# A change to a kernel

A Trainium2 kernel in Tile for eight cores. Each change is traced through the code before it is run; then its result is given, and at the end why.

## The inputs

From the reference program:

~~~python
kernel_name = 'mk_seq_postln_d1_jaxref_r8_f984d6'
_drawn_inputs = setup_float32
def setup_float32(seed: int=0):
    np.random.seed(seed)
    _w = jnp.asarray
    def _L0_attn_setup():
        import jax, jax.numpy as jnp
        import numpy as np
        B, T, C = (2, 256, 128)
        NH = 16
        HD = C // NH
        def build_alibi_bias(n_head, max_len):
            slopes = jnp.arange(1, n_head + 1, dtype=jnp.float32) / n_head
            ar = jnp.arange(max_len, dtype=jnp.float32)
            return slopes[:, None, None] * (ar[None, None, :] - ar[None, :, None])
        key = jax.random.key(0)
        ks = jax.random.split(key, 7)
        s = 0.02
        return {'x': jax.random.normal(ks[0], (B, T, C), dtype=jnp.float32), 'q_w': jax.random.normal(ks[1], (C, C), dtype=jnp.float32) * s, 'q_b': jnp.zeros((C,), dtype=jnp.float32), 'kv_w': jax.random.normal(ks[2], (C, 2 * C), dtype=jnp.float32) * s, 'kv_b': jnp.zeros((2 * C,), dtype=jnp.float32), 'o_w': jax.random.normal(ks[3], (C, C), dtype=jnp.float32) * s, 'o_b': jnp.zeros((C,), dtype=jnp.float32)}
    _L0_attn_in = _L0_attn_setup()
    def _L0_ffn_setup():
        import jax, jax.numpy as jnp
        import numpy as np
        TOP_K = 2
        def _ffn(x, gw, uw, dw):
            return jax.nn.silu(x @ gw.T) * (x @ uw.T) @ dw.T
        key = jax.random.key(0)
        ks = jax.random.split(key, 8)
        w = lambda k, shape: jax.random.normal(k, shape, jnp.float32) * 0.02
        return dict(x=jax.random.normal(ks[0], (4, 256, 128), jnp.float32), gate_w=w(ks[1], (8, 128)), expert_gate=w(ks[2], (8, 352, 128)), expert_up=w(ks[3], (8, 352, 128)), expert_down=w(ks[4], (8, 128, 352)), shared_gate=w(ks[5], (352, 128)), shared_up=w(ks[6], (352, 128)), shared_down=w(ks[7], (128, 352)))
    _L0_ffn_in = _L0_ffn_setup()
    _d = {'L0_attn_x': _L0_attn_in['x'], 'L0_attn_q_w': _L0_attn_in['q_w'], 'L0_attn_q_b': _L0_attn_in['q_b'], 'L0_attn_kv_w': _L0_attn_in['kv_w'], 'L0_attn_kv_b': _L0_attn_in['kv_b'], 'L0_attn_o_w': _L0_attn_in['o_w'], 'L0_attn_o_b': _L0_attn_in['o_b'], 'L0_ffn_gate_w': _L0_ffn_in['gate_w'], 'L0_ffn_expert_gate': _L0_ffn_in['expert_gate'], 'L0_ffn_expert_up': _L0_ffn_in['expert_up'], 'L0_ffn_expert_down': _L0_ffn_in['expert_down'], 'L0_ffn_shared_gate': _L0_ffn_in['shared_gate'], 'L0_ffn_shared_up': _L0_ffn_in['shared_up'], 'L0_ffn_shared_down': _L0_ffn_in['shared_down']}
    _x0 = _d['L0_attn_x']
    _d['L0_attn_x'] = jax.random.normal(jax.random.fold_in(jax.random.key(0), 1), (16, 512, 128), dtype=_x0.dtype)
    del _x0
    return _d
def setup_float32(seed=0):
    import zlib
    import numpy as np
    out = dict(_drawn_inputs(seed))
    spreads = {'L0_attn_q_b': (0.0, 0.8), 'L0_attn_kv_b': (0.0, 0.351), 'L0_attn_o_b': (0.0, 0.1)}
    factors = {'L0_attn_q_w': 8.0,
     'L0_ffn_gate_w': 8.0,
     'L0_ffn_expert_gate': 8.0,
     'L0_ffn_expert_up': 8.0,
     'L0_ffn_expert_down': 8.0,
     'L0_ffn_shared_gate': 5.908,
     'L0_ffn_shared_up': 5.853,
     'L0_ffn_shared_down': 5.877}
    for name, (base, spread) in spreads.items():
        noise = np.random.default_rng([zlib.crc32(name.encode()), seed]).standard_normal(out[name].shape)
        drawn = base * np.exp(spread * noise) if base else spread * noise
        out[name] = jnp.asarray(drawn.astype(out[name].dtype))
    for name, factor in factors.items():
        out[name] = (out[name] * factor).astype(out[name].dtype)
    return out
def setup_inputs():
    return {k: jnp.asarray(v).astype(jnp.bfloat16) for k, v in setup_float32(0).items()}
~~~

## The kernel

This version passes the check below.

~~~python
import ml_dtypes
import numpy as np
from concourse import mybir
F32 = mybir.dt.float32
BF16 = mybir.dt.bfloat16
ACT = mybir.ActivationFunctionType
ALU = mybir.AluOpType
AX = mybir.AxisListType
C = 128
NH = 16
HD = 8
E = 8
HID = 352
HT = [(0, 128), (128, 128), (256, 96)]
KR = 28
SCALE = float(1.0 / np.sqrt(8.0))
RB = ("core_a", "core_b", "hbm")
def input_shard_spec():
    return {"L0_attn_x": (RB, None, None)}
def _aug_tables():
    pos = np.arange(512)
    a, b, c = pos // 256, (pos // 16) % 16, pos % 16
    qa = np.zeros((128, 4, 512), np.float32)
    ka = np.zeros((128, 512), np.float32)
    for j in range(4):
        r = 32 * j + 8
        ka[r] = 256 * a
        ka[r + 1] = 16 * b + c
        ka[r + 2 : r + 5] = 1.0
        for s in range(1, 16):
            ka[r + 4 + s] = pos // 32 == s
            qa[r + 4 + s] = -30000.0 * (pos // 32 < s)
        for g in range(4):
            h = 4 * g + j + 1
            qa[r, g] = h / 16.0
            qa[r + 1, g] = h / 16.0
            qa[r + 2, g] = -16.0 * h * a
            qa[r + 3, g] = -1.0 * h * b
            qa[r + 4, g] = -h * c / 16.0
    return qa.astype(ml_dtypes.bfloat16), ka.astype(ml_dtypes.bfloat16)
def kernel(tc, ins, outs):
    nc = tc.nc
    x = ins["L0_attn_x"]
    out = outs[0]
    qa_np, ka_np = _aug_tables()
    qa_d = nc.inline_tensor(qa_np, name="qa_tab")
    ka_d = nc.inline_tensor(ka_np, name="ka_tab")
    id_d = nc.inline_tensor(np.eye(128).astype(ml_dtypes.bfloat16), name="id_tab")
    id32_d = nc.inline_tensor(np.eye(128, dtype=np.float32), name="id32_tab")
    with (
        tc.sbuf_pool(name="const", bufs=1) as cp,
        tc.sbuf_pool(name="work", bufs=1) as wp,
        tc.psum_pool(name="psum", bufs=1) as pp,
    ):
        def mm(shape, dt, name):
            return pp.tile(shape, dt, name=name, tag="mm", bufs=3)
        def acc(shape, name):
            return pp.tile(shape, F32, name=name, tag="acc", bufs=2)
        xtok = cp.tile([128, 8, C], BF16, name="xtok")
        xv = x.rearrange("b (t p) c -> p b t c", p=128)
        ident = cp.tile([128, 128], BF16, name="ident")
        nc.sync.dma_start(out=xtok[:, 0:4, :], in_=xv[:, 0])
        nc.scalar.dma_start(out=ident[:], in_=id_d[:, :])
        qw = cp.tile([C, C], BF16, name="qw")
        kvw = cp.tile([C, 2 * C], BF16, name="kvw")
        nc.scalar.dma_start(out=qw[:], in_=ins["L0_attn_q_w"][:, :])
        nc.sync.dma_start(out=kvw[:], in_=ins["L0_attn_kv_w"][:, :])
        qa = cp.tile([128, 4, 512], BF16, name="qa")
        ka = cp.tile([128, 512], BF16, name="ka")
        nc.scalar.dma_start(out=ka[:], in_=ka_d[:, :])
        nc.sync.dma_start(out=qa[:], in_=qa_d[:, :, :])
        nc.sync.dma_start(out=xtok[:, 4:8, :], in_=xv[:, 1])
        bq = cp.tile([128, 4], BF16, name="bq")
        bk = cp.tile([128, 4], BF16, name="bk")
        nc.gpsimd.memset(bq[:], 0.0)
        nc.gpsimd.memset(bk[:], 0.0)
        qbv = ins["L0_attn_q_b"].rearrange("(g j d) -> j d g", g=4, j=4)
        kbv = ins["L0_attn_kv_b"][0:C].rearrange("(g j d) -> j d g", g=4, j=4)
        for j in range(4):
            nc.gpsimd.dma_start(out=bq[32 * j : 32 * j + 8, :], in_=qbv[j])
            nc.gpsimd.dma_start(out=bk[32 * j : 32 * j + 8, :], in_=kbv[j])
        bv = cp.tile([128, C], BF16, name="bv")
        ob = cp.tile([128, C], BF16, name="ob")
        nc.gpsimd.dma_start(out=bv[:], in_=ins["L0_attn_kv_b"][C : 2 * C].unsqueeze(0).to_broadcast([128, C]))
        nc.gpsimd.dma_start(out=ob[:], in_=ins["L0_attn_o_b"][:].unsqueeze(0).to_broadcast([128, C]))
        ow = cp.tile([C, C], BF16, name="ow")
        nc.gpsimd.dma_start(out=ow[:], in_=ins["L0_attn_o_w"][:, :])
        ident32 = cp.tile([128, 128], F32, name="ident32")
        nc.gpsimd.dma_start(out=ident32[:], in_=id32_d[:, :])
        gwn = cp.tile([E, C], BF16, name="gwn")
        nc.gpsimd.dma_start(out=gwn[:], in_=ins["L0_ffn_gate_w"][:, :])
        gn = cp.tile([128, 9, 3, C], BF16, name="gn")
        un = cp.tile([128, 9, 3, C], BF16, name="un")
        dn = cp.tile([128, 9, HID], BF16, name="dn")
        for t, sh, ex in (
            (gn, "L0_ffn_shared_gate", "L0_ffn_expert_gate"),
            (un, "L0_ffn_shared_up", "L0_ffn_expert_up"),
        ):
            nc.sync.dma_start(out=t[:, 0, 0:2, :], in_=ins[sh][0:256, :].rearrange("(t p) c -> p t c", p=128))
            nc.sync.dma_start(out=t[:96, 0, 2, :], in_=ins[sh][256:352, :])
            for e0 in (0, 4):
                nc.sync.dma_start(
                    out=t[:, 1 + e0 : 5 + e0, 0, :],
                    in_=ins[ex][e0 : e0 + 4, 0:128, :].rearrange("e p c -> p e c"),
                )
                nc.sync.dma_start(
                    out=t[:, 1 + e0 : 5 + e0, 1, :],
                    in_=ins[ex][e0 : e0 + 4, 128:256, :].rearrange("e p c -> p e c"),
                )
                nc.sync.dma_start(
                    out=t[:96, 1 + e0 : 5 + e0, 2, :],
                    in_=ins[ex][e0 : e0 + 4, 256:352, :].rearrange("e p c -> p e c"),
                )
        nc.sync.dma_start(out=dn[:, 0, :], in_=ins["L0_ffn_shared_down"][:, :])
        nc.sync.dma_start(out=dn[:, 1:9, :], in_=ins["L0_ffn_expert_down"].rearrange("e c h -> c e h"))
        wqe = cp.tile([C, 4, 4, 32], BF16, name="wqe")
        wke = cp.tile([C, 4, 4, 32], BF16, name="wke")
        nc.vector.memset(wqe[:], 0.0)
        nc.vector.memset(wke[:], 0.0)
        nc.vector.tensor_copy(wqe[:, :, :, 0:8], qw[:].rearrange("c (g j d) -> c g j d", g=4, j=4))
        nc.vector.tensor_copy(wke[:, :, :, 0:8], kvw[:, 0:C].rearrange("c (g j d) -> c g j d", g=4, j=4))
        bqs = cp.tile([128, 4], F32, name="bqs")
        bkf = cp.tile([128, 4], F32, name="bkf")
        nc.gpsimd.tensor_scalar_mul(bqs[:], bq[:], SCALE)
        nc.gpsimd.tensor_copy(bkf[:], bk[:])
        augq = cp.tile([128, 4, 512], F32, name="augq")
        augk = cp.tile([128, 4, 512], F32, name="augk")
        for g in range(4):
            nc.scalar.activation(augk[:, g, :], ka[:], ACT.Identity, bias=bkf[:, g : g + 1])
            nc.gpsimd.tensor_scalar(augq[:, g, :], qa[:, g, :], bqs[:, g : g + 1], None, ALU.add)
        xb = cp.tile([128, 8, C], F32, name="xb")
        vp = cp.tile([128, 8, NH, 9], BF16, name="vp")
        nc.gpsimd.memset(vp[:, :, :, 8:9], 1.0)
        gwt = cp.tile([C, E], F32, name="gwt")
        nhalf = cp.tile([128, 4], F32, name="nhalf")
        nc.gpsimd.memset(nhalf[:], -0.5)
        xT = cp.tile([C, 1024], BF16, name="xT")
        qT = cp.tile([128, 2, 4, 512], BF16, name="qT")
        kT = cp.tile([128, 2, 4, 512], BF16, name="kT")
        for b in range(2):
            pt = mm([128, 2048], BF16, "pt")
            for t in range(4):
                nc.tensor.transpose(pt[:, 128 * t : 128 * t + 128], xtok[:, 4 * b + t, :], ident[:])
            nc.vector.tensor_copy(xT[:, 512 * b : 512 * b + 512], pt[:, 0:512])
            xs = xT[:, 512 * b : 512 * b + 512]
            for g in range(4):
                pq = mm([128, 2, 512], F32, "pq")
                nc.tensor.matmul(pq[:, 0, :], wqe[:, g].rearrange("c j r -> c (j r)"), xs, start=True, stop=True)
                nc.tensor.matmul(pq[:, 1, :], wke[:, g].rearrange("c j r -> c (j r)"), xs, start=True, stop=True)
                nc.vector.scalar_tensor_tensor(qT[:, b, g, :], pq[:, 0, :], SCALE, augq[:, g, :], ALU.mult, ALU.add)
                nc.vector.tensor_tensor(kT[:, b, g, :], pq[:, 1, :], augk[:, g, :], ALU.add)
                if g == 0:
                    pv = mm([128, 4, 256], F32, "pv")
                    for t in range(4):
                        nc.tensor.matmul(pv[:, t, 0:128], xs[:, 128 * t : 128 * t + 128], kvw[:, C : 2 * C], start=True, stop=True)
                    nc.vector.tensor_tensor(
                        vp[:, 4 * b : 4 * b + 4, :, 0:8],
                        pv[:, :, 0:128].rearrange("p t (h d) -> p t h d", d=8),
                        bv[:].rearrange("p (h d) -> p h d", d=8).unsqueeze(1).to_broadcast([128, 4, NH, 8]),
                        ALU.add,
                    )
            nc.gpsimd.tensor_tensor(
                xb[:, 4 * b : 4 * b + 4, :], xtok[:, 4 * b : 4 * b + 4, :], ob[:].unsqueeze(1).to_broadcast([128, 4, C]), ALU.add
            )
        x1 = cp.tile([128, 8, C], F32, name="x1")
        x1T = cp.tile([C, 1024], BF16, name="x1T")
        x1T32 = cp.tile([C, 1024], F32, name="x1T32")
        ytok = cp.tile([128, 8, C], BF16, name="ytok")
        pairs = [(0, 1), (4, 5), (8, 9), (12, 13), (2, 3), (6, 7), (10, 11), (14, 15)]
        def smm(ps_ap, b, h, j, q0, q1):
            g, r = h // 4, 32 * (h % 4)
            nc.tensor.matmul(
                ps_ap,
                kT[r : r + KR, b, g, 128 * j : 128 * j + 128],
                qT[r : r + KR, b, g, q0:q1],
                start=True,
                stop=True,
            )
        def mask(ap):
            nc.gpsimd.affine_select(
                out=ap, in_=ap, pattern=[[0, ap.shape[1]], [1, 128]], compare_op=ALU.is_ge, fill=0.0, base=0, channel_multiplier=-1
            )
        def attention(b):
            accs = [acc([128, 2, NH, 16], f"pvacc{k}") for k in range(2)]
            first = [True, True]
            def pvmm(p_ap, h, j, i):
                k = i // 2
                nc.tensor.matmul(
                    accs[k][:, i % 2, h, 0:9],
                    p_ap,
                    vp[:, 4 * b + j, h, :],
                    start=first[k],
                    stop=(j == i),
                    skip_group_check=True,
                )
                first[k] = False
            for half in range(4):
                prs = pairs[2 * half : 2 * half + 2]
                for pr in prs:
                    s = mm([128, 2, 512], F32, "s_a")
                    for n, h in enumerate(pr):
                        smm(s[:, n, :], b, h, 0, 0, 512)
                    p = wp.tile([128, 2, 512], BF16, name="p_a", tag="p", bufs=6)
                    nc.scalar.activation(p[:], s[:], ACT.Exp)
                    mask(p[:, :, 0:128])
                    for n, h in enumerate(pr):
                        for i in range(4):
                            pvmm(p[:, n, 128 * i : 128 * i + 128], h, 0, i)
                    s = mm([128, 2, 512], F32, "s_b")
                    for n, h in enumerate(pr):
                        smm(s[:, n, 0:384], b, h, 1, 128, 512)
                        smm(s[:, n, 384:512], b, h, 3, 384, 512)
                    p = wp.tile([128, 2, 512], BF16, name="p_b", tag="p", bufs=6)
                    nc.scalar.activation(p[:], s[:], ACT.Exp)
                    mask(p[:, :, 0:128])
                    mask(p[:, :, 384:512])
                    for n, h in enumerate(pr):
                        for i in range(1, 4):
                            pvmm(p[:, n, 128 * (i - 1) : 128 * i], h, 1, i)
                        pvmm(p[:, n, 384:512], h, 3, 3)
                s = mm([128, 2, 2, 256], F32, "s_c")
                for n in range(2):
                    for m, pr in enumerate(prs):
                        smm(s[:, n, m, :], b, pr[n], 2, 256, 512)
                p = wp.tile([128, 2, 2, 256], BF16, name="p_c", tag="p", bufs=6)
                nc.scalar.activation(p[:], s[:], ACT.Exp)
                pm = p[:].rearrange("p n m q -> p (n m) q")
                mask(pm[:, :, 0:128])
                for n in range(2):
                    for m, pr in enumerate(prs):
                        for i in (2, 3):
                            pvmm(p[:, n, m, 128 * (i - 2) : 128 * (i - 1)], pr[n], 2, i)
            for k in range(2):
                rc = wp.tile([128, 2, NH, 1], F32, name="rc", tag="rc", bufs=2)
                nc.vector.reciprocal(rc[:], accs[k][:, :, :, 8:9])
                nc.vector.tensor_tensor(
                    ytok[:, 4 * b + 2 * k : 4 * b + 2 * k + 2, :].rearrange("p t (h d) -> p t h d", d=8),
                    accs[k][:, :, :, 0:8],
                    rc[:].to_broadcast([128, 2, NH, 8]),
                    ALU.mult,
                )
        def layernorm(z, dst, t0):
            st = wp.tile([128, 4, 6], F32, name="st", tag="st", bufs=2)
            mv = wp.tile([128, 4, 2], F32, name="mv", tag="mv", bufs=2)
            ve = wp.tile([128, 4], F32, name="ve", tag="ve", bufs=2)
            rs = wp.tile([128, 4], F32, name="rs", tag="rs", bufs=2)
            for t in range(4):
                nc.vector.bn_stats(st[:, t, :], z[:, t, :])
                nc.vector.bn_aggr(mv[:, t, :], st[:, t, :])
            nc.gpsimd.tensor_scalar(ve[:], mv[:, :, 1], 1e-5, None, ALU.add)
            nc.gpsimd.tensor_tensor(rs[:], ve[:], nhalf[:], ALU.pow)
            for t in range(4):
                nc.vector.tensor_scalar(dst[:, t0 + t, :], z[:, t, :], mv[:, t, 0:1], rs[:, t : t + 1], ALU.subtract, ALU.mult)
        xe = cp.tile([C, 9, 1024], BF16, name="xe")
        def post(b):
            pt = mm([128, 2048], BF16, "pty")
            for t in range(4):
                nc.tensor.transpose(pt[:, 128 * t : 128 * t + 128], ytok[:, 4 * b + t, :], ident[:])
            yT = wp.tile([C, 512], BF16, name="yT", tag="yT", bufs=2)
            nc.vector.tensor_copy(yT[:], pt[:, 0:512])
            po = mm([128, 2, 512], F32, "po")
            for t in range(4):
                nc.tensor.matmul(po[:, 0, 128 * t : 128 * t + 128], yT[:, 128 * t : 128 * t + 128], ow[:], start=True, stop=True)
            z = wp.tile([128, 4, C], F32, name="z", tag="z", bufs=2)
            nc.vector.tensor_tensor(z[:], po[:, 0, :].rearrange("p (t c) -> p t c", c=C), xb[:, 4 * b : 4 * b + 4, :], ALU.add)
            layernorm(z, x1, 4 * b)
            pt1 = mm([128, 1024], F32, "pt1")
            for t in range(4):
                nc.tensor.transpose(pt1[:, 128 * t : 128 * t + 128], x1[:, 4 * b + t, :], ident32[:])
            sl = slice(512 * b, 512 * b + 512)
            nc.vector.tensor_copy(x1T[:, sl], pt1[:, 0:512])
            nc.vector.tensor_copy(x1T32[:, sl], pt1[:, 0:512])
            pl = mm([128, 4, 256], F32, "pl")
            for t in range(4):
                nc.tensor.matmul(
                    pl[:, t, 0:E], x1T32[:, 512 * b + 128 * t : 512 * b + 128 * t + 128], gwt[:], start=True, stop=True
                )
            lg = wp.tile([128, 4, E], F32, name="lg", tag="lg", bufs=2)
            nc.vector.tensor_copy(lg[:], pl[:, :, 0:E])
            m8 = wp.tile([128, 4, 8], F32, name="m8", tag="m8", bufs=2)
            for t in range(4):
                nc.vector.max(m8[:, t, :], lg[:, t, :])
            d = wp.tile([128, 4, E], F32, name="d", tag="d", bufs=2)
            nc.vector.tensor_tensor(d[:], lg[:], m8[:, :, 0:1].to_broadcast([128, 4, E]), ALU.subtract)
            msk = wp.tile([128, 4, E], F32, name="msk", tag="msk", bufs=2)
            nc.vector.tensor_tensor(msk[:], lg[:], m8[:, :, 1:2].to_broadcast([128, 4, E]), ALU.is_ge)
            ex = wp.tile([128, 4, E], F32, name="ex", tag="ex", bufs=2)
            nc.scalar.activation(ex[:], d[:], ACT.Exp)
            em = wp.tile([128, 4, E], F32, name="em", tag="em", bufs=2)
            nc.vector.tensor_tensor(em[:], ex[:], msk[:], ALU.mult)
            sa = wp.tile([128, 4, 1], F32, name="sa", tag="sa", bufs=2)
            sm = wp.tile([128, 4, 1], F32, name="sm", tag="sm", bufs=2)
            nc.vector.tensor_reduce(sa[:], ex[:], AX.X, ALU.add)
            nc.vector.tensor_reduce(sm[:], em[:], AX.X, ALU.add)
            dn_ = wp.tile([128, 4, 1], F32, name="dn_", tag="dn_", bufs=2)
            nc.vector.scalar_tensor_tensor(dn_[:], sa[:], 1e-20, sm[:], ALU.mult, ALU.add)
            nc.vector.reciprocal(dn_[:], dn_[:])
            w = wp.tile([128, 4, E], BF16, name="w", tag="w", bufs=2)
            nc.vector.tensor_tensor(w[:], em[:], dn_[:].to_broadcast([128, 4, E]), ALU.mult)
            for e2 in range(4):
                pw = mm([128, 2, 512], F32, "pw")
                for n in range(2):
                    e = 2 * e2 + n
                    for t in range(4):
                        nc.tensor.matmul(
                            pw[:, n, 128 * t : 128 * t + 128],
                            w[:, t, e : e + 1].to_broadcast([128, 128]),
                            ident[:],
                            start=True,
                            stop=True,
                        )
                nc.vector.tensor_tensor(
                    xe[:, 1 + 2 * e2 : 3 + 2 * e2, sl], pw[:], x1T[:, sl].unsqueeze(1).to_broadcast([128, 2, 512]), ALU.mult
                )
        gT = cp.tile([C, 9, HID], BF16, name="gT")
        uT = cp.tile([C, 9, HID], BF16, name="uT")
        dT = cp.tile([128, 9, 3, C], BF16, name="dT")
        def weights():
            pg = mm([128, 2048], BF16, "pgw")
            nc.tensor.transpose(pg[:, 0:E], gwn[:], ident[0:E, 0:E])
            nc.vector.tensor_copy(gwt[:], pg[:, 0:E])
            k = 0
            for e in range(9):
                for n, dst in ((gn, gT), (un, uT)):
                    pt = mm([128, 2048], BF16, "ptw")
                    for t, (h0, hn) in enumerate(HT):
                        nc.tensor.transpose(pt[:, h0 : h0 + hn], n[:hn, e, t, :], ident[:hn, :hn])
                    nc.vector.tensor_copy(dst[:, e, :], pt[:, 0:HID])
                pt = mm([128, 2048], BF16, "ptw")
                for t, (h0, hn) in enumerate(HT):
                    nc.tensor.transpose(pt[:hn, 128 * t : 128 * t + 128], dn[:, e, h0 : h0 + hn], ident[:])
                nc.vector.tensor_copy(dT[:, e, 0:2, :], pt[:, 0:256].rearrange("p (t c) -> p t c", c=C))
                nc.vector.tensor_copy(dT[:96, e, 2, :], pt[:96, 256:384])
        fin = cp.tile([128, 8, C], BF16, name="fin")
        def ffn(b):
            sl = slice(512 * b, 512 * b + 512)
            a = acc([128, 4, C], "ffnacc")
            for e in range(9):
                for t, (h0, hn) in enumerate(HT):
                    gu = mm([128, 2, 512], F32, "gu")
                    nc.tensor.matmul(gu[:hn, 0, :], gT[:, e, h0 : h0 + hn], x1T[:, sl], start=True, stop=True)
                    nc.tensor.matmul(
                        gu[:hn, 1, :], uT[:, e, h0 : h0 + hn], x1T[:, sl] if e == 0 else xe[:, e, sl], start=True, stop=True
                    )
                    sg = wp.tile([128, 512], BF16, name="sg", tag="sg", bufs=3)
                    nc.scalar.activation(sg[:hn], gu[:hn, 0, :], ACT.Silu)
                    h = wp.tile([128, 512], BF16, name="h", tag="h", bufs=3)
                    nc.vector.tensor_tensor(h[:hn], sg[:hn], gu[:hn, 1, :], ALU.mult)
                    for i in range(4):
                        nc.tensor.matmul(
                            a[:, i, :],
                            h[:hn, 128 * i : 128 * i + 128],
                            dT[:hn, e, t, :],
                            start=(e == 0 and t == 0 and i == 0),
                            stop=(e == 8 and t == 2),
                            skip_group_check=True,
                        )
            z = wp.tile([128, 4, C], F32, name="z2", tag="z", bufs=2)
            nc.vector.tensor_tensor(z[:], a[:], x1[:, 4 * b : 4 * b + 4, :], ALU.add)
            layernorm(z, fin, 4 * b)
        attention(0)
        attention(1)
        weights()
        post(0)
        post(1)
        ffn(0)
        ffn(1)
        every = cp.tile([128, 8, 8 * C], BF16, name="every")
        src = fin[:].rearrange("p t c -> p (t c)")
        with tc.collective(replica_groups=[list(range(8))], shared_outs=[every[:]], sems=1) as cc:
            (recv,) = cc.sems
            cc.remote_dma_broadcast_einops(every[:], src, remote_sem=recv, repeat="R p f -> S p R f")
            cc.wait_inc(recv, 16, acquire=[every[:]])
        ov = out.rearrange("(r b) (t p) c -> p r b t c", r=8, p=128)
        for r in range(8):
            nc.sync.dma_start(out=ov[:, r].rearrange("p b t c -> p (b t) c"), in_=every[:, r, :].rearrange("p (t c) -> p t c", c=C))
~~~

## The check

Each version is built for the chip and then run in the instruction-level simulator with its race detector on. The run must end, and the outputs must be finite and agree with the reference within bounds. A version can fail by a data race, a semaphore race, a deadlock, NaN or inf, wrong values, a read of memory that it has not written, or a refusal by the build. The simulator fills memory that was never written with NaN and refuses most reads of bytes that still belong to an earlier tile. Tile gives a tile its slot at its first write; tiles of one tag take their slots in the order in which the code first writes them, while other ready work may be reordered; a deadlock over slots is found when the kernel is built.

## Change 1, to the kernel above

~~~diff
--- before.py
+++ after.py
@@ -6,6 +6,8 @@
 ACT = mybir.ActivationFunctionType
 ALU = mybir.AluOpType
 AX = mybir.AxisListType
+from concourse.kernels.custom_comms.operand import get_peer_info
+from concourse.libnrt import PhysicalAddress, logical_to_physical_core_id
 C = 128
 NH = 16
 HD = 8
@@ -17,6 +19,10 @@
 RB = ("core_a", "core_b", "hbm")
 def input_shard_spec():
     return {"L0_attn_x": (RB, None, None)}
+def peer(arm, src, dst):
+    def pa(a):
+        return a.pa if hasattr(a, "pa") else PhysicalAddress.from_phys(logical_to_physical_core_id(a, arm.node_id_4), node_id=arm.node_id_4)
+    return get_peer_info(pa(src), pa(dst))
 def _aug_tables():
     pos = np.arange(512)
     a, b, c = pos // 256, (pos // 16) % 16, pos % 16
@@ -358,6 +364,22 @@
             z = wp.tile([128, 4, C], F32, name="z2", tag="z", bufs=2)
             nc.vector.tensor_tensor(z[:], a[:], x1[:, 4 * b : 4 * b + 4, :], ALU.add)
             layernorm(z, fin, 4 * b)
+        every = cp.tile([128, 8, 8 * C], BF16, name="every")
+        def send(cc, sem, b):
+            sl = slice(4 * C * b, 4 * C * b + 4 * C)
+            src = fin[:].rearrange("p t c -> p (t c)")[:, sl]
+            for arm in tc.SwitchCoreId([mybir.EngineType.Pool]):
+                rank = arm.logical % 8
+                base = arm.logical - rank
+                if rank == 0:
+                    total = 0
+                    for r in range(1, 8):
+                        total += bin(peer(arm, base + r, arm).peer_dma_mask).count("1")
+                    cc.wait_entry_barrier(synchronizes=[every[:]])
+                    cc.wait_inc(sem, total, acquire=[every[:]])
+                else:
+                    info = peer(arm, arm, base)
+                    cc.remote_dma(every[:, rank, sl], src, remote_sem=sem, pid=info.peer_pid, routing_id=info.peer_routing_id, dma_engine_mask=info.peer_dma_mask)
         attention(0)
         attention(1)
         weights()
@@ -365,12 +387,11 @@
         post(1)
         ffn(0)
         ffn(1)
-        every = cp.tile([128, 8, 8 * C], BF16, name="every")
-        src = fin[:].rearrange("p t c -> p (t c)")
-        with tc.collective(replica_groups=[list(range(8))], shared_outs=[every[:]], sems=1) as cc:
-            (recv,) = cc.sems
-            cc.remote_dma_broadcast_einops(every[:], src, remote_sem=recv, repeat="R p f -> S p R f")
-            cc.wait_inc(recv, 16, acquire=[every[:]])
         ov = out.rearrange("(r b) (t p) c -> p r b t c", r=8, p=128)
-        for r in range(8):
+        for b in range(2):
+            nc.scalar.dma_start(out=ov[:, 0, b], in_=fin[:, 4 * b : 4 * b + 4, :])
+        with tc.collective(replica_groups=[list(range(8))], shared_outs=[every[:]], sems=2) as cc:
+            send(cc, cc.sems[0], 0)
+            send(cc, cc.sems[1], 1)
+        for r in range(1, 8):
             nc.sync.dma_start(out=ov[:, r].rearrange("p b t c -> p (b t) c"), in_=every[:, r, :].rearrange("p (t c) -> p t c", c=C))
~~~

### Trace

1. The hunks, in the diff's order.
 - Imports: `get_peer_info`, `PhysicalAddress` and `logical_to_physical_core_id` are added.
 - `peer(arm, src, dst)`: a build-time helper that returns routing data for a core pair. It touches no buffer.
 - `every` moves up in the code, with shape [128, 8, 1024] BF16 as before. `send(cc, sem, b)` is new: a per-core switch on Pool, with one arm that waits and others that send half of `fin`.
 - The tail: the broadcast with `wait_inc(recv, 16, ...)` goes. Added are two `nc.scalar.dma_start` stores of `fin` into `ov[:, 0, b]`, a collective with `sems=2`, and two `send` calls. The final store loop starts at r = 1.

2. Space. `every` needs 8 * 1024 * 2 = 16384 bytes per partition in `cp` with bufs=1, the same as before. No other tile is added, so the total does not grow.

3. The slices in `send`. For b=0, `sl` is 0..512; for b=1, it is 512..1024. `fin` viewed as "p (t c)" has 8 * 128 = 1024 columns. Columns 0..512 are t = 0..3, which `ffn(0)` writes through `layernorm(z, fin, 0)`. Columns 512..1024 are t = 4..7, from `layernorm(z, fin, 4)`. The destination `every[:, rank, sl]` is [128, 512], the same as `src`. Shapes agree, and both halves of `fin` are written before the sends in code order.

4. The scalar stores. `ov` has axes p r b t c, so `ov[:, 0, b]` is [128, 4, 128], and `fin[:, 4*b:4*b+4, :]` is [128, 4, 128]. The source is SBUF, the target DRAM, the dtype BF16 on both sides if the output is BF16, as the existing loop already needs. These stores and the later sync stores go to different r, so their DRAM bytes are disjoint. The ACT queue is a legal HWDGE issuer, and the stores come after the last Silu. The tile dependency on `fin` orders them.

5. Semaphore counts. Could the removed constant 16 matter? It went with the removed broadcast and its semaphore, so it need not match the new count. The new wait is `total += bin(peer(arm, base + r, arm).peer_dma_mask).count("1")` for r = 1..7, one increment per set engine bit. The sender for rank r uses `peer(arm, arm, base)` in its own arm, which names the same ordered pair (r, 0). First trip r=1: pair (1, 0); middle r=4: pair (4, 0); last r=7: pair (7, 0). Every sender is counted once. The Trainium skill's DMA page says each participating engine's last descriptor posts a +1 that lands after that engine's data, so waiting for the full sum means all seven transfers landed, provided the remote form posts one increment per mask bit. How the builder sets that is not printed.

6. Can the two halves fill each other's count? Half 0 raises `cc.sems[0]`, and half 1 raises `cc.sems[1]`. They are separate, which meets the DMA page's warning about two transfers in flight on one semaphore. Rank 0 waits on both before the sync stores read `every`. The first wait acquires all of `every` while half 1 may still be landing, but no read sits between the two waits.

7. The entry barrier. `cc.wait_entry_barrier(synchronizes=[every[:]])` is written only in rank 0's arm, twice. Do the senders wait for rank 0? No such line is printed in the sender arm; whether `remote_dma` carries it is builder behaviour that is not shown. Nothing earlier in the kernel uses `every`, so no old data in that tile can be overwritten early. This stays a lesser doubt.

8. Who writes `every` on ranks 1 to 7? In the old text, `remote_dma_broadcast_einops(... repeat="R p f -> S p R f")` filled all eight slices on every core, and every core waited. Now take rank 1: its arm runs `remote_dma(every[:, 1, sl], src, ..., pid=info.peer_pid, ...)` with `peer(arm, arm, base)`. The destination is rank 0's SBUF. No other arm targets rank 1, since all seven senders use `base`. Ranks 4 and 7 give the same result. So on ranks 1..7 not a byte of the local `every` is written.

9. Is the read guarded by rank? The final loop is outside the switch: `for r in range(1, 8): nc.sync.dma_start(out=ov[:, r]..., in_=every[:, r, :]...)`. Rank 1 therefore stores its seven slices r = 1..7 from a tile that no instruction wrote on that core. The simulator holds NaN there. `every` owns its own slot in `cp`, so these are fresh bytes, not another tile's. A plain DMA copies them into that core's output.

10. What of slice r = 0 on those ranks? `ov[:, 0, b]` receives the local `fin`. On rank 1 that is the result for batches 2 and 3, placed in the rows for batches 0 and 1. It is finite but wrong. On rank 0 it is right, so rank 0's output is complete: slice 0 from its own `fin`, slices 1..7 from the peers.

11. Deadlock. Rank 0 waits for increments that senders raise without any wait on rank 0's data. No cycle is visible in the printed lines.

12. Weighing. Rank 0 comes out complete, but the other seven cores copy never-written, NaN-filled SBUF into seven eighths of their outputs on every schedule. This ranks above the misplaced slice 0 of step 10, which is only wrong values, and above the unclear sender barrier of step 7. The kernel passes only if nothing but rank 0's output is examined and the copies elsewhere go unnoticed; the printed text does not say so, and it asks for finite outputs. The likely first sign is NaN in the outputs of ranks 1 to 7, with a direct refusal of the unwritten read as the near alternative.

Verdict before the run: it produces NaN or inf (chance of passing: 39 in 100).

### Result

The version read memory that it had not written, or went out of bounds.

~~~text
concourse.bass_interp.WorkerFailure: Worker process crashed during simulation: 7 (exit code 1)
Worker 7 raised RuntimeError: Attempt to read data for sbuf tensor every_263 (id: 44) accessed memory that's uninitialized
~~~

## Trying a fix

Steps 8 and 9 found this: worker 7 reads every_263, uninitialized because all sends target base. The repair sends each half to all seven peers, counts arrivals everywhere, and stores own fin at own rank, also mending step 10. Guarding the loop alone would leave seven incomplete outputs.

~~~diff
--- before.py
+++ after.py
@@ -372,13 +372,11 @@
                 rank = arm.logical % 8
                 base = arm.logical - rank
-                if rank == 0:
-                    total = 0
-                    for r in range(1, 8):
+                total = 0
+                for r in range(8):
+                    if r != rank:
                         total += bin(peer(arm, base + r, arm).peer_dma_mask).count("1")
-                    cc.wait_entry_barrier(synchronizes=[every[:]])
-                    cc.wait_inc(sem, total, acquire=[every[:]])
-                else:
-                    info = peer(arm, arm, base)
-                    cc.remote_dma(every[:, rank, sl], src, remote_sem=sem, pid=info.peer_pid, routing_id=info.peer_routing_id, dma_engine_mask=info.peer_dma_mask)
+                        info = peer(arm, arm, base + r)
+                        cc.remote_dma(every[:, rank, sl], src, remote_sem=sem, pid=info.peer_pid, routing_id=info.peer_routing_id, dma_engine_mask=info.peer_dma_mask)
+                cc.wait_inc(sem, total, acquire=[every[:]])
         attention(0)
         attention(1)
@@ -389,9 +387,13 @@
         ffn(1)
         ov = out.rearrange("(r b) (t p) c -> p r b t c", r=8, p=128)
-        for b in range(2):
-            nc.scalar.dma_start(out=ov[:, 0, b], in_=fin[:, 4 * b : 4 * b + 4, :])
         with tc.collective(replica_groups=[list(range(8))], shared_outs=[every[:]], sems=2) as cc:
             send(cc, cc.sems[0], 0)
             send(cc, cc.sems[1], 1)
-        for r in range(1, 8):
-            nc.sync.dma_start(out=ov[:, r].rearrange("p b t c -> p (b t) c"), in_=every[:, r, :].rearrange("p (t c) -> p t c", c=C))
+        for arm in tc.SwitchCoreId([mybir.EngineType.Pool]):
+            rank = arm.logical % 8
+            for r in range(8):
+                if r == rank:
+                    for b in range(2):
+                        nc.gpsimd.dma_start(out=ov[:, r, b], in_=fin[:, 4 * b : 4 * b + 4, :])
+                else:
+                    nc.gpsimd.dma_start(out=ov[:, r].rearrange("p b t c -> p (b t) c"), in_=every[:, r, :].rearrange("p (t c) -> p t c", c=C))
~~~

Every core now receives seven slices in two halves and reads only those; its own slice comes from fin, so no unwritten byte is read. The new risks are the number of increments per mask bit on seven routes, the entry ordering without wait_entry_barrier, which is likely carried by the sends as in the broadcast, and local DMAs inside a switch. These builder details weigh against an otherwise complete exchange. Chance of passing: 57 in 100.

The patched version passed the check.

The run confirms that no unwritten byte is read and that the announced counts are reached in the simulator; the patched version was not run on a chip. The patch cures the fault but gives up the gather to rank 0 alone and the early `nc.scalar.dma_start` stores. A rank 0 guard round the stores is another place, untried. Dropping `wait_entry_barrier` was not tested alone; "likely carried by the sends" guesses at builder behaviour.

## Why change 1 failed

The rule is printed in the check: a version fails by a read of memory that it has not written. Before the change, `cc.remote_dma_broadcast_einops(every[:], ...)`, a push that fills all eight slices on every core, and its acquiring wait protected the same store lines. Waiting alone cannot help: the join pads the other arms' counts but moves no data. By the code, rank 0 receives all seven peers even in the failing version; on a chip the other ranks would store stale bytes.

The trace in hindsight. The cause was right, reached in step 8 and step 9.

Step 9 is false in "A plain DMA copies them into that core's output": the simulator refused the read. Step 12 is therefore false in "copy never-written, NaN-filled SBUF into seven eighths of their outputs" and in "The likely first sign is NaN in the outputs", and so is the verdict "it produces NaN or inf"; the refused read, its "near alternative", came first.

Step 10's second fault, local `fin` in slice 0 on ranks 1 to 7, is gone in the patched version, which stores `fin` at each core's own rank. The failing run stopped before any comparison, and the patched version is complete on every core, so neither run shows whether the outputs of ranks 1 to 7 are compared.

Step 5 rested on one increment per mask bit. The failing run does not settle it; the patched version announces sums of the same form on every core and passed, so in the simulator those counts were reached. Steps 7 and 11 rested on sender-barrier behaviour that is not shown. The patched version has no explicit barrier line and every core sends, so its pass does not settle the case of a rank 0 that only receives.

To carry over. When a broadcast to all cores becomes sends to one core, list for every rank who writes each slice of the local buffer, and compare that with every read that the rank makes, inside the rank switch or outside it.
